# A change to a kernel

A Trainium2 kernel in Tile. Each change is traced through the code before it is run; then its result is given, and at the end why.

## The inputs

From the reference program:

~~~python
kernel_name = 'mk_cond_seq_d2_seqx_r2_6e005e'
~~~

The reference program's inputs, by name, type and shape:

~~~text
x: float32 [2, 2048, 512]
cond_1024: float32 [2, 512]
mask_BxSxSx11_ik0: int32 [2, 2048, 2048, 11]
L0_cond_Wq: float32 [512, 512]
L0_cond_bq: float32 [512]
L0_cond_Wk: float32 [512, 512]
L0_cond_bk: float32 [512]
L0_cond_Wv: float32 [512, 512]
L0_cond_bv: float32 [512]
L0_cond_Wo: float32 [512, 512]
L0_cond_bo: float32 [512]
L0_cond_Wln1: float32 [512, 1024]
L0_cond_bln1: float32 [1024]
L0_cond_Wln2: float32 [512, 1024]
L0_cond_bln2: float32 [1024]
L0_cond_W1: float32 [512, 2048]
L0_cond_b1: float32 [2048]
L0_cond_W2: float32 [2048, 512]
L0_cond_b2: float32 [512]
L1_cond_W_self: float32 [512, 1024]
L1_cond_b_self: float32 [512]
L1_cond_w_bias: float32 [11]
L1_cond_b_bias: float32 []
L1_cond_Wq: float32 [2, 512, 512]
L1_cond_bq: float32 [2, 512]
L1_cond_Wk: float32 [2, 512, 512]
L1_cond_bk: float32 [2, 512]
L1_cond_Wout: float32 [2, 16, 32, 512]
L1_cond_bout: float32 [2, 512]
~~~

## The kernel

This version passes the check below. Parts that the changes do not touch are left out, as marked.

~~~python
import math
from collections import deque
from contextlib import ExitStack, contextmanager
import concourse.bass as bass
import concourse.tile as tile
from concourse import mybir
from concourse.bass import ds, ts
from concourse.masks import make_identity
from concourse._compat import with_exitstack
F32 = mybir.dt.float32
F32R = mybir.dt.float32r
F16 = mybir.dt.float16
# ... lines 13 to 17 left out
PSUM = bass.MemoryType.PSUM
DRAM = bass.MemoryType.DRAM
P = 128
B, S, D = 2, 2048, 512
KC = D // P
H, HD = 16, 32
# ... lines 24 to 26 left out
NT = S // P
TB = 512
NTB = S // TB
# ... lines 30 to 33 left out
HM = H * M
NR = 4 * M
SCALE = 1.0 / math.sqrt(HD)
# ... lines 37 to 40 left out
EQ = 4
# ... lines 42 to 82 left out
        self.tile, self.writes, self.reads, self.all = tile, [], [], set()
        self.before = last.all if last is not None else ()
class Order:
# ... lines 86 to 91 left out
        self.tc, self.on, self.gate = tc, False, None
# ... lines 93 to 114 left out
        c, op.after = cost(engine, name, outs[0], ins, kw)
# ... lines 116 to 161 left out
    def flush(self):
# ... lines 163 to 187 left out
        while len(done) < len(self.ops):
            best = None
            for e, f in self.free.items():
# ... lines 191 to 194 left out
                if pend[e] and (not at or min(at) > pend[e][0][0]):
                    r = max(f, pend[e][0][0])
                    while pend[e] and pend[e][0][0] <= r + AHEAD:
                        r1, i, op = heapq.heappop(pend[e])
# ... lines 199 to 230 left out
        for op in done:
# ... lines 232 to 238 left out
            if op.behind is not None and op.engine == "POOL":
# ... lines 240 to 248 left out
def kind(engine, name, args, ins):
    if engine == "PE":
        wide = ins[0].dtype not in (F16, BF16)
        return F32 if wide else SHORT if math.prod(c for _, c in args[0].ap[1:]) < 128 else HALF
    if engine == "ACT" and name == "activation":
        f = args[2]
        return None if f in (AF.Identity, AF.Relu, AF.Square) else f
    return None
def shares_port(engine, name, out, ins, kw):
# ... lines 258 to 264 left out
    if name in ("tensor_copy", "tensor_scalar") and len(ours) == 1:
        return getattr(out.tensor, "space", None) != PSUM and kw.get("accum_out") is None
    return len(ours) > 1
def cost(engine, name, out, ins, kw):
# ... lines 269 to 274 left out
        after = total / row * (9 + row / 24.5) / 16
# ... lines 276 to 278 left out
    psum = any(getattr(a.tensor, "space", None) == PSUM for a in ins)
# ... lines 280 to 283 left out
    if engine == "ACT":
        return (52 if psum else 93) + 0.8325 * n + 93 * min(pointers, 1), 0.0
# ... lines 286 to 288 left out
    fast = name in ("tensor_copy", "tensor_scalar", "memset") and not psum
# ... lines 290 to 298 left out
class Slots:
    def __init__(self, order, pool, plan):
        self.order, self.pool, self.plan, self.turn = order, pool, plan, {}
    def __call__(self, tag, shape, dtype, name):
        ring = self.plan.get(tag, [tag])
        i = self.turn[tag] = self.turn.get(tag, -1) + 1
        slot = ring[i % len(ring)]
# ... lines 306 to 308 left out
def places():
    w = lambda *ranges: [f"w{i}" for a, b in ranges for i in range(a, b)]
    h = lambda *ranges: [f"h{i}" for a, b in ranges for i in range(a, b)]
    el = [f"el{i}" for i in range(4)]
    q = [f"q{i}" for i in range(3)]
    plan = {
# ... lines 315 to 318 left out
        "squares": ["l0"], "g_c": ["l1"], "g_b": ["l2"], "w2": ["vf0", "ab0", "el0", "el1"],
        "bnd": ["h9"], "mag": ["el3"], "part": ["eh2"], "mod_row": ["w9"],
        "va": w((2, 4), (0, 2)), "va_rest": ["l2", "l3"], "el": el,
        "ab": ["ab0", "ab1"], "sums": ["l0"], "os": ["l4", "l5"],
        "vs": w((4, 5)), "bv": ["vf1"], "bo": w((6, 7)), "qk2": w((15, 17)), "u2": ["h9"],
        "wg": w((5, 7)), "x": w((7, 9)), "uf": ["l1"], "ep": ["ep0", "ep1"],
        "m2": ["m2_0", "m2_1"], "m1": ["m1_0", "m1_1"], "tr": ["tr_0", "tr_1"],
        "m3": ["m3_0", "m3_1"], "mv": ["mv_0", "mv_1"], "rstd": ["rstd_0", "rstd_1"],
        "bn": ["bn_0", "bn_1"],
        "wo": [f"v{i}" for i in range(4)], "xr": ["vf0", "vf1"], "xr_a": ["vf0", "vf1"] + h((4, 6)), "ob": ["h8", "h9"],
# ... lines 329 to 334 stand in the diff
        "wbl": ["l0"], "ai": ["l1", "vf0", "vf1"], "af": ["l2"], "cv": ["l3"], "lab1": ["l4", "l5", "l6", "l7"],
        "cvt": ["v3"], "oo": ["v2"],
# ... lines 337 to 344 stand in the diff
@with_exitstack
def transformer_then_graph_attention(
    ctx, tc, x, condT, mask, Wq, bqC, Wk, bkC, Wv, bv, Wo, bo, Wln1, bln1C, Wln2, bln2C,
    W1, b1C, W2, b2, WselfN, WselfT, bselfC, brows, wbias, bbias, gWqT, gbqC, gWkT, gbkC,
    gWoutT, kmask, gmask, out,
):
    nc = tc.nc
    const = ctx.enter_context(tc.tile_pool(name="const", bufs=1))
    dram = ctx.enter_context(tc.tile_pool(name="dram", bufs=1, space=DRAM))
    sb_pool = ctx.enter_context(tc.tile_pool(name="slots", bufs=1))
    ps_pool = ctx.enter_context(tc.tile_pool(name="banks", bufs=1, space=PSUM))
    ident = const.tile([P, P], F32, name="ident", tag="ident")
    make_identity(nc, ident)
    order = Order(tc)
    T, V, A, G, Q = (Engine(order, n, e) for n, e in (
        ("PE", nc.tensor), ("DVE", nc.vector), ("ACT", nc.scalar), ("POOL", nc.gpsimd),
        ("SP", nc.sync)))
    sb = Slots(order, sb_pool, places())
    bank = Slots(order, ps_pool, {
        "up": ["s0", "s1", "s2", "av", "misc"], "late": ["av", "misc"], "st": ["s0", "s1", "s2"], "mx0": ["x0", "x1"],
        "mx1": ["x2"], "ph": ["x1", "x2", "av"], "gs": ["misc", "s0", "s1"], "gp": ["s2", "x0"],
        "pg": ["x1", "x2", "av"]})
    def fixed(shape, name, dtype=F32):
        return const.tile(shape, dtype, name=name, tag=name)
    def load(t, src):
        Q.dma_start(out=t, in_=src)
        return t
    def copy(eng, dst, src):
        if eng is A:
            A.copy(dst, src)
        elif eng is G:
            G.tensor_scalar(dst, src, 1.0, 0.0, ALU.mult, ALU.add)
        else:
            V.tensor_copy(dst, src)
    def split(hi, lo, src, eh, el):
        copy(eh, hi, src)
        el.tensor_tensor(lo, src, hi if hi.dtype == F16 else hi.bitcast(F32), ALU.subtract)
    def mm3(acc, lh, ll, rh, rl, start, stop):
        T.matmul(acc, lhsT=lh, rhs=rh, start=start, stop=False)
        T.matmul(acc, lhsT=lh, rhs=rl, start=False, stop=False)
        T.matmul(acc, lhsT=ll, rhs=rh, start=False, stop=stop)
    kpf = lambda w: w.rearrange("(k p) f -> p k f", p=P)
    eps = fixed([P, 1], "eps")
    G.memset(eps, EPS)
    mods = fixed([P, 2, 2 * KC, B], "mods")
    qb_c = fixed([P, B, KC, 2], "qb_c")
    gsum = fixed([P, B * NT], "gsum")
    qk_dram = [[dram.tile([2, D, S], F16, name=f"qk_{b}_{w}", tag=f"qk_{b}_{w}")
                for w in range(2)] for b in range(B)]
    ud_dram = [dram.tile([2, D, S // 2], F16, name=f"ud_{b}", tag=f"ud_{b}") for b in range(B)]
    h_dram = [[dram.tile([2, KC, P, TB], F32, name=f"h_{b}_{tb}", tag=f"h_{b}_{tb}")
               for tb in range(NTB)] for b in range(1)]
    v_dram = [dram.tile([S, H * VC], F16, name=f"v_{b}", tag=f"v_{b}") for b in range(B)]
    o_dram = [[dram.tile([S, P], F32, name=f"o_{b}_{g}", tag=f"o_{b}_{g}")
# ... lines 399 to 404 stand in the diff
    vmul_dram = dram.tile([1, D], F32, name="vmul_row", tag="vmul_row")
    cond_dram = dram.tile([B, D], F32, name="cond_row", tag="cond_row")
    row_dram = [dram.tile([P, 32], F16, name=f"row_{n}", tag=f"row_{n}") for n in range(4)]
    def load_x(b, tb, tag):
        return [load(sb(tag, [P, 2, D], F32, f"x_{b}_{tb}_{i}"),
                     x[b, tb * TB + i * TB // 2:tb * TB + (i + 1) * TB // 2, :]
                     .rearrange("(t p) f -> p t f", p=P)) for i in range(2)]
    order.on = True
    cond_t = load(fixed([P, KC, B], "cond_t"), condT)
    bln = [load(fixed([P, 2 * KC], f"bln{i}"), bc) for i, bc in enumerate((bln1C, bln2C))]
    bqk = fixed([P, 2, KC], "bqk")
    for i, src in enumerate((bqC, bkC)):
        load(bqk[:, i], src)
    x_first = [load_x(0, 0, "x_a")]
    w_ln = sb("raw", [P, KC, 2, D], F32, "w_ln")
    for k in range(KC):
        load(w_ln[:, k], Wln1[ts(k, P), :].rearrange("p (h f) -> p h f", h=2))
# ... lines 422 to 424 left out
    def load_qk(i, cols):
        for n, src in enumerate((Wq, Wk)):
            load(w_qk[i][:, n], kpf(src)[:, :, cols])
# ... lines 428 to 430 left out
    w_vr = load(sb("raw", [P, KC, D], F32, "w_v"), kpf(Wv))
    bv_b = load(sb("bv", [P, D], F32, "bv_b"), bv.partition_broadcast(P))
    x_first.append(load_x(0, 1, "x_a"))
    load_qk(1, slice(P, D))
    b1_c = load(fixed([P, NFC], "b1_c"), b1C)
    def modulation(i, oc, w, pm):
        for k in range(KC):
            T.matmul(pm[:, 0:B], lhsT=w(k), rhs=cond_t[:, k, :], start=(k == 0),
                     stop=(k == KC - 1))
        yield
        V.tensor_scalar(mods[:, i, oc, :], pm[:, 0:B], bln[i][:, oc:oc + 1],
# ... lines 442 to 454 left out
    for k in range(KC):
        for i in range(2):
            T.matmul(pr[i][0:B, :], lhsT=cond_t[:, k, :], rhs=w_ln[:, k, i, :], start=(k == 0),
                     stop=(k == KC - 1))
    mod_row = sb("mod_row", [B, 2, D], F32, "mod_row")
    A.copy(mod_row[:, 0], pr[0][0:B, :])
    V.tensor_copy(mod_row[:, 1], pr[1][0:B, :])
    pm = up()
    for oc in range(2 * KC):
        T.transpose(pm[:, oc * B:(oc + 1) * B], mod_row[:, oc // KC, ts(oc % KC, P)],
                    ident[0:B, 0:B])
    V.tensor_tensor(mods[:, 0], pm[:, 0:2 * KC * B].rearrange("p (o b) -> p o b", b=B),
                    bln[0].unsqueeze(2).to_broadcast([P, 2 * KC, B]), ALU.add)
    V.tensor_scalar(mods[:, 0, 0:KC], mods[:, 0, 0:KC], 1.0, None, ALU.add)
    squares = sb("squares", [P, 2 * KC * B], F32, "squares")
    V.tensor_tensor(squares, mods[:, 0].rearrange("p o b -> p (o b)"),
                    mods[:, 0].rearrange("p o b -> p (o b)"), ALU.mult)
# ... lines 472 to 479 left out
    def balance(g0, g1):
        bound = up()
        for g in range(g0, g1):
            w2 = sb("w2", [P, 2, KC, P], BF16, f"w2_{g}")
            A.activation(w2, raw_qk(g), AF.Square)
            for n in range(2):
                for k in range(KC):
                    T.matmul(bound[:, n * KC + g:n * KC + g + 1], lhsT=w2[:, n, k, :],
# ... lines 488 to 490 left out
        A.activation(bnd, bound[:, 0:2 * KC].rearrange("p (n g) -> p n g", n=2)[:, :, gs], AF.Sqrt,
                     scale=1024.0)
# ... lines 493 to 496 left out
        A.activation(mag[:, 1], mag[:, 0], AF.Sqrt)
# ... lines 498 to 503 left out
    def split_weights(n, g, tag):
        t = sb(tag, [P, 2, KC, P], F32R, f"w{n}_{g}")
        for i in range(2):
            k2 = slice(2 * i, 2 * i + 2)
            split(t[:, 0, k2], t[:, 1, k2], raw_qk(g)[:, n, k2], A, V if g == 0 and n else G)
        return t
    def store_weights(n, g, t):
        Q.dma_start(out=w_dram[n][g], in_=t.bitcast(F32).rearrange("p v k c -> p (v k c)"))
    w_first = [split_weights(n, 0, "wg_a") for n in range(2)]
    w_v, vmul = [], []
    def value_weights():
        bound = up()
        for i in range(2):
            w2 = sb("w2", [P, 2, D], BF16, f"w2_v{i}")
            A.activation(w2, w_vr[:, 2 * i:2 * i + 2], AF.Square)
            for k in range(2):
                T.matmul(bound, lhsT=g_b[:, 2 * i + k, :], rhs=w2[:, k, :], start=(i + k == 0),
                         stop=(i + k == 2))
        bnd = sb("bnd", [P, D], F32, "bnd")
        A.activation(bnd, bound, AF.Sqrt, scale=1024.0)
# ... lines 524 to 527 left out
        part = sb("part", [P, 2, D], I32, "part")
        V.tensor_scalar(part[:, 0], bnd.bitcast(I32), 0x7F800000, None, ALU.bitwise_and)
        V.tensor_scalar(part[:, 1], bnd.bitcast(I32), 0x7F800000, 0x7F800000, ALU.bitwise_xor,
                        ALU.bitwise_and)
        V.tensor_scalar(mag, part[:, 0].bitcast(F32), 2.0 ** -14, None, ALU.mult)
        Q.dma_start(out=vmul_dram, in_=mag[0:1])
        vmul.append(load(fixed([P, KC], "vmul"), vmul_dram.rearrange("o (g p) -> p (o g)", p=P)))
        V.tensor_scalar(bnd, part[:, 1].bitcast(F32), 2.0 ** 13, None, ALU.mult)
        V.tensor_tensor(bv_b, bv_b, bnd, ALU.mult)
        for v in range(2):
            w_v.append([sb("wv", [P, 2, D], F32R, f"wv_{v}_{i}") for i in range(2)])
        for k in range(KC):
            V.tensor_tensor(w_vr[:, k], w_vr[:, k], bnd, ALU.mult)
            split(w_v[0][k // 2][:, k % 2], w_v[1][k // 2][:, k % 2], w_vr[:, k], A, G)
# ... lines 542 to 548 left out
                yield
    def statistics(src, n, name, mv=None, rs=None):
        mv = sb("mv", [P, n, 2], F32, f"mv_{name}") if mv is None else mv
        rs = sb("rstd", [P, n], F32, f"rs_{name}") if rs is None else rs
        for i in range(n):
            st = sb("bn", [P, 6], F32, f"st_{name}_{i}")
            V.bn_stats(st, src(i))
            V.bn_aggr(mv[:, i, :], st)
            yield mv, rs
        A.activation(rs, mv[:, :, 1], AF.Sqrt, bias=eps)
# ... lines 559 to 565 stand in the diff
        else:
            mv, rs = stats
# ... lines 568 to 576 stand in the diff
            A.activation(pt, pt, AF.Identity, bias=mods[:, ln, KC + c, b:b + 1],
                         scale=mods[:, ln, c, b:b + 1])
            split(hi(c), lo(c), pt, A, V)
            yield HOLD if c == 0 else None
    whole, kept = [], {}
    def features(b, tb, p, name):
        if p:
            whole[:] = [sb(f"h{v}1", [P, KC, TB], F32R, f"h{v}_{b}_{tb}") for v in "hl"]
            return [[t[:, c] for c in range(KC)] for t in whole]
        return [[sb(f"h{v}{p}", [P, TB], F32R, f"h{v}_{b}_{tb}_{c}{name}") for c in range(KC)]
                for v in "hl"]
    def first_norm(b, tb, ps, xt, fast, to, stats=None):
        to[b, tb] = features(b, tb, tb % 2 if fast else 0, "")
        hi, lo = to[b, tb]
        yield from norm_block(ps, xt, 0, b, f"a{b}_{tb}", lambda c: hi[c], lambda c: lo[c],
                              stats)
        for v in range(2 if b == 0 else 0):
            if fast and tb % 2:
                Q.dma_start(out=h_dram[b][tb][v].rearrange("c p t -> p c t"), in_=whole[v].bitcast(F32))
            else:
                for c in range(KC):
                    Q.dma_start(out=h_dram[b][tb][v, c], in_=to[b, tb][v][c].bitcast(F32))
    def reload(b, tb, to, name):
        to[b, tb] = features(b, tb, 0, name)
        for c in range(KC):
            for v in range(2):
                Q.dma_start(out=to[b, tb][v][c].bitcast(F32), in_=h_dram[b][tb][v, c])
    def project(b, tb, ps, hi, lo, fast, groups=range(NG), values=True):
# ... lines 605 to 608 left out
        def product(operands):
# ... lines 610 to 612 left out
            pp = ps()
            for k in range(KC):
                lh, ll, rh, rl = operands(k)
                for v, (a, c) in enumerate(((lh, rh), (lh, rl), (ll, rh))):
                    T.matmul(pp, lhsT=a, rhs=c, start=(k == 0 and v == 0),
# ... lines 618 to 623 left out
        def scaled(w, g, pp):
            A.activation(pp, pp, AF.Identity, bias=bqk[:, w, g:g + 1], scale=qk_scale[:, w, g:g + 1])
        def finish_q(g, pp, dst):
            scaled(0, g, pp)
            o2 = sb("qk2", [P, 2, TB], F16, f"q2_{b}_{tb}_{g}")
            def one():
                split(o2[:, 0, :], o2[:, 1, :], pp, A, V)
                Q.dma_start(out=dst, in_=o2)
            side.append(one)
        def finish_k(g, pp, dst):
# ... lines 634 to 638 left out
            def one():
                A.copy(k1, first)
                split(o2[:, 0, :], o2[:, 1, :], pp, A, V)
                Q.dma_start(out=dst, in_=o2)
            def two():
                V.tensor_tensor(second, second, k1, ALU.subtract)
            def three():
                split(u2[:, 0], u2[:, 1], second, A, V)
                Q.dma_start(out=ud_dram[b][:, ts(g, P), ts(tb, TB // 2)]
                            .rearrange("v p t -> p v t"), in_=u2)
            side.extend((one, two, three))
        for g in groups:
            for w in range(2):
                if fast:
                    wg = w_first[w]
                else:
                    if len(groups) > 1 or (w, g) not in kept:
                        wg = kept[w, g] = sb("wg", [P, 2, KC, P], F32R, f"wg_{b}_{tb}_{g}_{w}")
                        Q.dma_start(out=wg.bitcast(F32).rearrange("p v k c -> p (v k c)"),
# ... lines 658 to 660 left out
                for pp in product(lambda k: (wgh[k], wgl[k], hi[k], lo[k])):
                    yield
                dst = qk_dram[b][w][:, ts(g, P), ts(tb, TB)].rearrange("v p t -> p v t")
                (finish_k if w else finish_q)(g, pp, dst)
                yield
        def finish_v(t, pp):
            vs = sb("vs_a" if fast else "vs", [P, H, VC], F16, f"vs_{b}_{tb}_{t}")
            v3 = pp.rearrange("p (h d) -> p h d", d=HD)
            def high():
                copy(A, vs[:, :, 1:1 + HD], v3)
                G.memset(vs[:, :, 0:1], 1.0)
            def low():
                V.tensor_tensor(vs[:, :, 1 + HD:VC], v3, vs[:, :, 1:1 + HD], ALU.subtract)
                Q.dma_start(out=v_dram[b][tb * TB + t * P:tb * TB + (t + 1) * P, :],
                            in_=vs.rearrange("p h c -> p (h c)"))
            side.extend((high, low))
        for t in range(4 if values else 0):
            for pp in product(lambda k: (hi[k][:, ts(t, P)], lo[k][:, ts(t, P)],
# ... lines 679 to 712 left out
    es, ehs, els, parts, ends = [], [], {}, {}, []
    def put(dst, src, low):
        for v, part in enumerate((0, 1, 0) if low == 1 else (0, 0, 1)):
# ... lines 716 to 740 left out
        T.matmul(mxs[m, c], lhsT=qst[n % 2][0:3 * HD, t // 8, t % 8 // 4, ts(t % 4, P)],
                 rhs=ust[0][:, n % 2, half] if c else kst[n % 3][0:3 * HD, half, :, 0:TB // 2],
                 start=True, stop=True)
# ... lines 744 to 752 left out
        V.tensor_tensor_reduce(out=sums, in0=mxs.pop((m, 0)), in1=mxs.pop(m), scale=1.0,
                               scalar=-3.4e38, op0=ALU.add, op1=ALU.max,
                               accum_out=m2s[n][:, t, half:half + 1])
# ... lines 756 to 760 left out
        A.activation(m3, m1, AF.Identity, bias=top_c, scale=-1.0 / ONE)
# ... lines 762 to 766 left out
        Q.dma_start(out=rd, in_=tr)
        Q.dma_start(out=qst[n % 2][3 * HD:KS, j].rearrange("v i t -> v (i t)")
                    .rearrange("v (j a c) -> v j a c", a=4, c=32),
                    in_=rd.rearrange("(a v j) c -> v j a c", a=4, v=4)[0:2])
# ... lines 771 to 773 left out
        T.matmul(sts[i], lhsT=kst[n % 3][:, kt // 8, kt % 8 // 4, ts(kt % 4, P)],
                 rhs=qst[n % 2][:, qb // 2, qb % 2], start=True, stop=True)
# ... lines 776 to 779 left out
    def exponents(i):
# ... lines 781 to 788 left out
        gates[u] = A.activation(es[u // EQ % 3][:, u % EQ, ts(i % 2, TB)], sts.pop(i), AF.Exp,
                                scale=SCALE)
# ... lines 791 to 795 left out
        G.dma_start(out=eh[:, 0:n], in_=e[:, 0:n])
    def low_parts(u):
# ... lines 798 to 801 left out
        el = els[u] = sb("el", [P, 2 * TB], F16, f"el_{u}")
# ... lines 803 to 805 left out
    def add(av, n, kt, hi, lo, start=False, stop=False):
# ... lines 807 to 829 left out
    def weigh(u):
# ... lines 831 to 837 left out
        eh, el = ehs[u // EQ % 3][:, u % EQ], els.pop(u)
# ... lines 839 to 847 left out
    def weighed(n, qb, av):
# ... lines 849 to 919 left out
    def output(ps, b, groups, bo_b, tail=""):
        ng = len(groups)
        def loaded(t):
            i, r = b * NTB + t // 4, ts(t % 4, P)
            ob = sb("ob" + tail, [P, ng, P], F32, f"ob_{b}_{groups[0]}_{t}")
            for k, g in enumerate(groups):
                Q.dma_start(out=ob[:, k, :], in_=o_dram[b][g][ts(t, P), :])
            xr = sb("xr" if b else "xr_a", [P, D], F32, f"xr_{b}_{groups[0]}_{t}")
            Q.dma_start(out=xr, in_=x[b, ts(t, P), :] if 0 in groups else x1_dram[i][r, :])
            return ob, xr
        new = loaded(0)
        yield
        for t in range(NT):
            i, r = b * NTB + t // 4, ts(t % 4, P)
            ob, xr = new
            pt = ps()
            for k in range(ng):
                T.transpose(pt[:, ts(k, P)], ob[:, k, :], ident)
            if 0 in groups:
                G.tensor_tensor(xr, xr, bo_b, ALU.add)
            pv = pt[:, 0:ng * P].rearrange("p (g t) -> p g t", g=ng)
            o2 = sb("oo2" + tail, [P, 2, ng, P], F32R, f"oo2_{b}_{groups[0]}_{t}")
            A.copy(o2[:, 0], pv)
            V.tensor_tensor(o2[:, 1], pv, o2[:, 0].bitcast(F32), ALU.subtract)
            if t + 1 < NT:
                new = loaded(t + 1)
            yield
            pp = ps()
# ... lines 948 to 953 left out
            Q.dma_start(out=x1_dram[i][r, :], in_=xr)
            yield
    def later_setup(ps):
        for oc in range(2 * KC):
            w = load(sb("ob", [P, KC, P], F32, f"wln2_{oc}"), kpf(Wln2)[:, :, ts(oc, P)])
            yield
            yield from modulation(1, oc, lambda k: w[:, k, :], ps())
        bself_c = load(fixed([P, KC], "bself_c"), bselfC)
        for b in range(B):
            G.tensor_copy(qb_c[:, b, :, 1], bself_c)
        for fc in range(KC):
            w = load(sb("ob", [P, KC, P], F32, f"wsq_{fc}"), kpf(WselfT[D:2 * D])[:, :, ts(fc, P)])
            yield
            pq = ps()
            for k in range(KC):
                T.matmul(pq[:, 0:B], lhsT=w[:, k, :], rhs=cond_t[:, k, :], start=(k == 0),
# ... lines 970 to 972 left out
        for b in range(B):
            pr = ps()
            for fc in range(KC):
                T.matmul(pr[0:2, ts(fc, P)], lhsT=qb_c[:, b, fc, :], rhs=ident, start=True,
# ... lines 977 to 979 left out
            Q.dma_start(out=cond_dram[b:b + 1], in_=row)
            yield
    gt_dram = [dram.tile([KC, P, D], F32, name=f"gt_{d}", tag=f"gt_{d}") for d in range(2)]
    gbq = fixed([P, 2, KC], "gbq")
    gy = fixed([P, 2, KC, B, 2], "gy")
    def folded_queries(ps):
        load(gbq, gbqC)
        ws = [load(sb("ws", [P, 2, D], F32, f"ws_{j}"),
                   WselfN[ts(j, 2 * P), :].rearrange("(c p) f -> p c f", p=P)) for j in range(2)]
        yield
        for d in range(2):
            for c in range(KC):
                w = load(sb("wq", [P, KC, P], F32, f"wq_{d}_{c}"), kpf(gWqT[d])[:, :, ts(c, P)])
                yield
                pk = ps()
                for fc in range(KC):
                    T.matmul(pk, lhsT=w[:, fc, :], rhs=ws[fc // 2][:, fc % 2], start=(fc == 0),
# ... lines 997 to 1001 left out
                Q.dma_start(out=gt_dram[d][c], in_=t)
                yield
                pk = ps()
                for fc in range(KC):
                    T.matmul(pk[:, 0:2 * B], lhsT=w[:, fc, :], rhs=qb_c[:, :, fc, :],
# ... lines 1007 to 1010 left out
                yield
    h2 = {}
    def second_norm(ps, i, xtag):
        xt = [load(sb(xtag, [P, 2, D], F32, f"x1_{i}_{j}"),
                   x1_dram[i][j * TB // 2:(j + 1) * TB // 2].rearrange("(t p) f -> p t f", p=P))
              for j in range(2)]
        yield
        hi, lo = h2[i] = [], []
        def new(to, name):
# ... lines 1020 to 1026 stand in the diff
        pair_scores(m, 1)
        pair_scores(m, 0)
        magnitude(m)
        largest(m)
    def early(n, j):
        for f in (load_differences, load_queries, load_keys):
            f(n, j)
    def beside(work, others, every):
        for i, _ in enumerate(work):
            if i % every == every - 1:
# ... lines 1037 to 1041 left out
    def norm(tb):
        xt = x_first[tb] if tb < 2 else load_x(0, tb, "x_a")
        return first_norm(0, tb, up, xt, True, h1)
    def some(tb, groups, values, ps=up):
        return project(0, tb, ps, *h1[0, tb], True, groups, values)
# ... lines 1047 to 1049 left out
    for _ in range(7):
# ... lines 1051 to 1062 left out
    for m in range(NT // 2):
# ... lines 1064 to 1069 left out
    for j in range(2):
        for m in range(NT // 2 if j == 0 else NT, NT + j * NT):
            first_largest(m)
        largest_rows(0, j)
    for i in range(3):
        es.append(sb(f"q{i}", [P, EQ, 2 * TB], F32, f"e_{i}"))
# ... lines 1076 to 1080 left out
    for i in range(3):
        ehs.append(sb(f"eh{i}", [P, EQ, 2 * TB], F16, f"eh_{i}"))
    for c in range(2):
        pair_scores(NU, 1 - c)
    def rest_of(b, groups):
        for tb in range(NTB):
            reload(b, tb, h1, f"_{groups[0]}")
            yield
            yield from project(b, tb, misc, *h1.pop((b, tb)), False, groups, False)
    mv1, rs1 = fixed([P, NT, 2], "mv_all"), fixed([P, NT], "rs_all")
    def second_statistics():
        for tb in range(NTB):
            xt = load_x(1, tb, "x")
            yield
            for i in range(4):
                st = sb("bn", [P, 6], F32, f"st_b_{tb}_{i}")
                V.bn_stats(st, xt[i // 2][:, i % 2, :])
                V.bn_aggr(mv1[:, tb * 4 + i, :], st)
                yield
    def second_batch():
        A.activation(rs1, mv1[:, :, 1], AF.Sqrt, bias=eps)
        V.reciprocal(rs1, rs1)
        for tb in range(NTB):
            xt = load_x(1, tb, "x")
            yield
            yield from first_norm(1, tb, misc, xt, False, h1,
                                  (mv1[:, tb * 4:tb * 4 + 4], rs1[:, tb * 4:tb * 4 + 4]))
            yield from project(1, tb, misc, *h1.pop((1, tb)), False)
    def to_half():
        yield from rest_of(0, (1,))
        others = second_statistics()
        for i, _ in enumerate(rest_of(0, (2, 3))):
# ... lines 1113 to 1115 left out
        for _ in others:
            pass
        yield from second_batch()
    def from_half():
        yield from later_setup(misc)
        yield from output_weights()
        bo_b = from_half.bo_b = load(sb("bo", [P, D], F32, "bo_b"), bo.partition_broadcast(P))
# ... lines 1123 to 1157 left out
                    t = sb("w16", [P, 2, 2, KC * 2 * P], F32R, f"w_{j}")
# ... lines 1159 to 1215 left out
    NCH = 2 * HM // P
# ... lines 1217 to 1223 left out
    def folded():
# ... lines 1225 to 1231 left out
        def spill(dst, shape, src, eh, el):
            n_f[0] += 1
            both = sb("fs", [shape[0], 2, *shape[1:]], F32R, f"fs_{n_f[0]}")
            for v in range(2):
                t = both[:, v]
                if v == 0:
                    hi = t
# ... lines 1239 to 1246 left out
        gate = fixed([P, B], "gate40")
        for b in range(B):
            V.tensor_scalar(gate[:, b:b + 1], gsum[:, b * NT:b * NT + 1], 0.0, None, ALU.not_equal)
            pt = misc()
            T.matmul(pt[0:1, 0:P], lhsT=gate[:, b:b + 1], rhs=ident, start=True, stop=True)
            V.tensor_copy(g40[0:1, b, :], pt[0:1, 0:M])
            x2t = fw(x2_dram[b * NTB][0:P, :])
            px = misc()
# ... lines 1255 to 1260 left out
        rows = [sb("fv", [2, D], F32, f"rows_{b}") for b in range(B)]
# ... lines 1262 to 1264 left out
        for fc in range(KC):
# ... lines 1266 to 1272 left out
            for b in range(B):
                T.matmul(pk[:, b * M:(b + 1) * M], lhsT=rows[b][:, ts(fc, P)],
# ... lines 1275 to 1277 left out
        for d in range(2):
            kbd = [sb("kbd", [P, B, 4, M], F32, f"kbd_{d}_{c}") for c in range(KC)]
            for c in range(KC):
                w = fw(kpf(gWkT[d])[:, :, ts(c, P)])
                pk = misc()
                for k in range(KC):
                    T.matmul(pk[:, 0:B * M], lhsT=w[:, k, :],
# ... lines 1285 to 1293 left out
            for k in range(KC):
                w = fw(gt_dram[d].rearrange("c p f -> p c f")[:, :, ts(k, P)])
                for half in range(2):
                    pk = misc()
                    for c in range(2):
                        T.matmul(pk[:, ts(c, B * NR)], lhsT=w[:, 2 * half + c, :],
# ... lines 1300 to 1302 left out
                    parts = [sb("fq", [P, B, 2, NR], F32R, f"fq_{n_f[0]}_{v}") for v in range(2)]
                    split(*parts, pk[:, 0:2 * B * NR].rearrange("p (c b x) -> p b c x", c=2, b=B),
                          A, V)
                    for b in range(B):
                        for v in range(2):
                            Q.dma_start(out=gq_dram[b][v][:, d * KC + k, ts(half, 2 * NR)]
                                        .rearrange("p (c x) -> p c x", c=2),
                                        in_=parts[v][:, b].bitcast(F32))
                    yield
            for b in range(B):
                pk = misc()
                for c in range(KC):
                    T.matmul(pk[0:2, ts(c, NR)], lhsT=gy[:, d, c, b, :],
# ... lines 1316 to 1319 left out
                Q.dma_start(out=uc_dram[b][:, d, :], in_=both)
                yield
            pk = misc()
            for k in range(KC):
                w = fv(gWoutT[d][ts(k, P), :])
                T.matmul(pk[0:B * M, :], lhsT=kv[:, k].rearrange("p b m -> p (b m)"), rhs=w,
                         start=(k == 0), stop=(k == KC - 1))
            both = sb("fs", [B * M, 2, D], F32R, f"gvf_{d}")
            split(both[:, 0], both[:, 1], pk[0:B * M, :], A, V)
            for b in range(B):
                for v in range(2):
                    Q.dma_start(out=gv_dram[b][v][:, d].rearrange("h m f -> m h f"),
# ... lines 1332 to 1335 left out
    def graph_weights():
        gm = load(fixed([P, NCH, HC], "gm"), gmask)
        for b in range(B):
            for c in range(NQ):
                if b == 0:
                    t = [weight([P, NB, HM], f"gq_{v}_{c}") for v in range(2)]
                elif c < 2:
                    if c == 0:
                        t4 = sb("w16", [P, 4, NB, HM], F32R, "gq_1")
# ... lines 1345 to 1348 left out
                for v in range(2):
                    u = slice(c * NB, min((c + 1) * NB, 2 * KC))
                    Q.dma_start(out=t[v][:, 0:u.stop - u.start].bitcast(F32),
                                      in_=gq_dram[b][v][:, u, :])
                    gq[b][v].append(t[v])
                yield
            if b == 0:
                for c in range(2):
                    for v in range(2):
                        t = weight([P, 2, D], f"wx_{v}_{c}")
                        Q.dma_start(out=t.bitcast(F32), in_=wx_dram[v][:, ts(c, 2), :])
                        wx.append(t)
                    yield
            if b == 0:
                t = [weight([P, NCH, HC, HD], f"gv_{v}") for v in range(2)]
            else:
                t = sb("w8", [P, 2, NCH, HC, HD], F32R, "gv_1")
                t = [t[:, v] for v in range(2)]
            for v in range(2):
                gc = load(sb("gc", [P, NCH, HD], F32, f"gc_{b}_{v}"),
                          gv_dram[b][v].rearrange("h d m f -> (h d m) f")
                          .rearrange("(c p) f -> p c f", p=P))
                V.tensor_tensor(t[v], gc.unsqueeze(2).to_broadcast([P, NCH, HC, HD]),
# ... lines 1372 to 1378 stand in the diff
    next(w_work)
    next(w_work)
    fold_work, graph_work = folded(), graph_weights()
    last_exp = gates[N - 1]
    g2_t = sb("g2", [P, 2, 2, TB], F32R, "g2")
    for i in range(B * NTB):
        hi, lo = h2.pop(i)
        nxt = second_norm(misc, i + 1, "x1") if i + 1 < B * NTB else None
        held = None
        gs = {}
        def mlp_out(fc):
            g2 = gs.pop(fc)
# ... lines 1391 to 1393 left out
        def residual(t):
            rt = load(sb("res", [P, D], F32, f"res_{i}_{t}"), x1_dram[i][ts(t, P), :])
            G.tensor_tensor(rt, rt, b2_b, ALU.add)
            return rt
        for fc in range(NFC):
# ... lines 1399 to 1402 left out
            for k in range(KC):
                mm3(ph, w1h[fc // 2][:, k, f], w1l[fc // 2][:, k, f], hi[k], lo[k],
                    k == 0, k == KC - 1)
            if fc == NFC - 1 and nxt is not None:
# ... lines 1407 to 1411 left out
            order.gate = last_exp
            last_gelu = A.activation(gf, ph, AF.Gelu, bias=b1_c[:, fc:fc + 1])
            order.gate = None
            g2 = gs[fc] = g2_t[:, fc % 2, 0], g2_t[:, fc % 2, 1]
            split(g2[0], g2[1], gf, V, V)
            if nxt is not None and held is None:
# ... lines 1418 to 1421 left out
            elif i <= NTB:
                for _ in range(2):
                    next(lab_work, None)
            elif i < B * NTB - 1:
                for _ in range(2):
                    next(fold_work, None)
            elif fc >= 4:
                next(graph_work, None)
        res = [residual(t) for t in range(4)]
        mlp_out(NFC - 2)
        mlp_out(NFC - 1)
        for t in range(4):
# ... lines 1434 to 1439 stand in the diff
                for _ in work:
                    pass
    def psum():
        n_up[0] += 1
        return bank("pg", [P, TB], F32, f"pg_{n_up[0]}")
# ... lines 1445 to 1453 stand in the diff
        Q.dma_start(out=rows[:, i], in_=brows[1 + i:2 + i].partition_broadcast(P))
    for i in range(2):
        G.tensor_add(r1, r1, rows[:, i])
    gate = fixed([P, B * NT], "gate")
# ... lines 1458 to 1464 stand in the diff
        b, t = i // NT, i % NT
# ... lines 1466 to 1481 stand in the diff
        b = i // NT
        w = sb("sc", [P, H, 2, M], F32, f"sc_{i}")
        for d in range(2):
            pa_ = bank("gs", [P, TB], F32, f"gs_{i}_{d}")
            for k in range(KC):
                u = d * KC + k
                mm3(pa_[:, 0:HM], xh[:, k, :], xl[:, k, :], gq[b][0][u // NB][:, u % NB, :],
                    gq[b][1][u // NB][:, u % NB, :], k == 0, k == KC - 1)
            V.tensor_tensor(w[:, :, d], pa_[:, 0:HM].rearrange("p (h m) -> p h m", m=M),
                            ct[:, d].rearrange("p (h m) -> p h m", m=M), ALU.add)
        G.tensor_tensor(w, w, oo[:, 0].unsqueeze(1).to_broadcast([P, H, 2, M]), ALU.mult)
        G.tensor_add(w, w, oo[:, 1].unsqueeze(1).to_broadcast([P, H, 2, M]))
# ... lines 1494 to 1496 left out
        G.tensor_sub(wf, wf, mx.unsqueeze(2).to_broadcast([P, 2 * H, M]))
        order.gate = last_gelu
        A.activation(wf, wf, AF.Exp)
        order.gate = None
# ... lines 1501 to 1504 left out
        return x2t, xh, xl, co, w
    def graph_outputs(i, x2t, xh, xl, co, w):
        b, t = i // NT, i % NT
        wth, wtl = wtt[i % 2 * 2], wtt[i % 2 * 2 + 1]
        wf = w.rearrange("p h d m -> p (h d m)")
        for c0, c1 in ((0, 3), (3, NCH)):
            pt = psum()
            for c in range(c0, c1):
                T.transpose(pt[:, ts(c - c0, P)], wf[:, ts(c, P)], ident)
            split(wth[:, c0:c1], wtl[:, c0:c1],
                  pt[:, 0:(c1 - c0) * P].rearrange("p (c t) -> p c t", t=P), A, V)
        pp = bank("gp", [P, TB], F32, f"gp_{i}")
        for k in range(KC):
            mm3(pp, xh[:, k, :], xl[:, k, :], wx[k // 2 * 2][:, k % 2, :],
                wx[k // 2 * 2 + 1][:, k % 2, :], k == 0, False)
        for c in range(NCH):
            f = slice(c * P // (2 * M) * HD, (c * P // (2 * M) + HC) * HD)
            mm3(pp[:, f], wth[:, c], wtl[:, c], *(gv[b][v][:, c].rearrange("p h f -> p (h f)")
                                                  for v in range(2)), False, c == NCH - 1)
        o = sb("o", [P, D], F32, f"o_{i}")
        V.tensor_tensor(co, pp, co, ALU.add)
# ... lines 1526 to 1538 stand in the diff
    import concourse.bacc as bacc
    from concourse.bass_utils import run_bass_kernel_spmd
    given = {k: np.asarray(v) for k, v in inputs.items()}
    f = lambda n: given["L0_cond_" + n]
    g = lambda n: given["L1_cond_" + n]
    cols = lambda a: np.ascontiguousarray(a.reshape(-1, P).T)
    f32 = np.float32
    kmask = np.zeros((P, 4), f32)
    row = np.arange(2 * HM).reshape(-1, P)
    gmask = (row[:, :, None] // (2 * M) == row[:, :1, None] // (2 * M) + np.arange(-(-P // (2 * M))))
    for h in range(4):
        kmask[h * HD:(h + 1) * HD, h] = 1
    args = {
# ... lines 1552 to 1557 left out
        "W1": f("W1"), "b1C": cols(f("b1")), "W2": f("W2"), "b2": f("b2"),
        "WselfN": g("W_self")[:, :D], "WselfT": g("W_self").T, "bselfC": cols(g("b_self")),
# ... lines 1560 to 1579 left out
~~~

## The check

Each version is built for the chip and then run in the instruction-level simulator with its race detector on. The run must end, and the outputs must be finite and agree with the reference within bounds. A version can fail by a data race, a semaphore race, a deadlock, NaN or inf, wrong values, a read of memory that it has not written, or a refusal by the build. The simulator fills memory that was never written with NaN and refuses most reads of bytes that still belong to an earlier tile. Tile gives a tile its slot at its first write; tiles of one tag take their slots in the order in which the code first writes them, while other ready work may be reordered; a deadlock over slots is found when the kernel is built. The race detector takes semaphore waits and drains, with what follows from them, as order. Queue order serves between TensorE's matmuls and transposes, except in the row-tile case below; on another engine it does not order a compute instruction's write after an earlier compute instruction's read, whatever the distance. It also counts as data races, when nothing orders them, two engines on one PSUM bank and 32-partition quadrant, reads included; two matmuls from different row tiles of one tiling mode into one bank and quadrant; and two Pool instructions in which different Q7 cores both read or both write the same 16 partitions, the cores being counted from each operand's start partition. A wait on an engine's compute instruction covers its earlier compute instructions. Most reads of SBUF or PSUM bytes last written under another tensor's name are refused, padding included.

## Change 1, to the kernel above

~~~diff
--- before.py
+++ after.py
@@ -329,6 +329,7 @@
         "oo2": w((15, 17)), "x1_a": w((7, 9)), "ob_b": ["l0"], "oo2_b": ["v2"],
         "w": w((4, 6), (7, 9), (2, 4), (14, 15), (11, 13), (9, 10), (15, 17), (10, 11), (13, 14),
                (0, 2)),
+        "turned": ["ep0", "ep1"], "x2h": w((6, 7), (0, 2)),
         "w8": ["eh0", "eh1"], "w16": q, "gh": h((0, 4), (8, 9)), "gl": h((4, 8), (9, 10)),
         "x1": ["v0", "v1"], "wr": ["ab0", "ab1"] + el[2:4], "gf": el[0:2],
         "g2": ["eh2"], "b2": w((6, 7)), "res": el[2:4] + ["ab0", "ab1"],
@@ -337,8 +338,8 @@
         "fw": ["vf0", "vf1"], "fv": ["ab0", "ab1"], "fs": ["v2"], "fq": ["l0", "l1", "l2", "l3"],
         "ws": w((4, 6)), "wq": h((0, 2)), "ft": h((2, 4)),
         "kbd": ["l4", "l5", "l6", "l7"], "gc": ["l4", "l5", "l6", "l7"], "kv": ["v3"], "kh": ["m1_0", "m1_1"],
-        "x2t": ["vf0", "vf1", "ab0", "ab1"], "oos": ["l0", "l1", "l2", "l3"], "sc": ["v0", "v1", "v2"],
-        "rw": ["v3"], "r1": ["h2"], "rows": ["v2"], "co": h((3, 4), (4, 8)),
+        "x2t": ["vf0", "vf1", "ab0", "ab1"] + el[0:2], "oos": ["l0", "l1", "l2", "l3"], "sc": [f"v{i}" for i in range(4)],
+        "rw": h((0, 2)), "r1": ["h2"], "rows": ["v2"], "co": h((3, 10)),
         "gmx": ["mv_0", "mv_1"], "gsm": ["tr_0", "tr_1"], "o": el[2:4],
     }
     return plan
@@ -399,6 +400,8 @@
                for g in range(NG)] for b in range(B)]
     x1_dram = [dram.tile([TB, D], F32, name=f"x1_{i}", tag=f"x1_{i}") for i in range(B * NTB)]
     x2_dram = [dram.tile([TB, D], F32, name=f"x2_{i}", tag=f"x2_{i}") for i in range(B * NTB)]
+    x2t_dram = [dram.tile([2, D, P], F32, name=f"x2t_{i}", tag=f"x2t_{i}") for i in range(B * NT)]
+    n2_dram = [dram.tile([D, TB], F32, name=f"n2_{i}", tag=f"n2_{i}") for i in range(B * NTB)]
     lab_dram = [dram.tile([P, 4 * M], F32, name=f"lab_{i}", tag=f"lab_{i}") for i in range(B * NT)]
     w_dram = [[dram.tile([P, 2 * KC * P], F32, name=f"w_{n}_{g}", tag=f"w_{n}_{g}")
                for g in range(NG)] for n in range(2)]
@@ -559,7 +562,21 @@
         V.reciprocal(rs, rs)
         yield mv, rs
     HOLD = "hold"
-    def norm_block(ps, xt, ln, b, name, hi, lo, stats=None):
+    n_turned = [0]
+    def turn(src, dst, parts=None):
+        n_turned[0] += 1
+        y = sb("turned", [P, D], F32, f"turned_{n_turned[0]}")
+        V.transpose(y, src)
+        to = [(y, dst)]
+        if parts is not None:
+            A.copy(parts.bitcast(F32R), y)
+            G.tensor_tensor(y.bitcast(F32R), y, parts, ALU.subtract)
+            to = [(parts, dst[0]), (y, dst[1])]
+        for src, dst in to:
+            for i in range(4):
+                Q.dma_start(out=dst[:, ts(i, 32)].rearrange("(j a) t -> a j t", a=32),
+                            in_=src[ts(i, 32)].rearrange("a (j t) -> a j t", t=32))
+    def norm_block(ps, xt, ln, b, name, hi, lo, stats=None, turned=None):
         if stats is None:
             for mv, rs in statistics(lambda t: xt[t // 2][:, t % 2, :], 4, name):
                 yield
@@ -568,9 +585,21 @@
         for t in range(4):
             r = xt[t // 2][:, t % 2, :]
             V.tensor_scalar(r, r, mv[:, t, 0:1], rs[:, t:t + 1], ALU.subtract, ALU.mult)
+            if turned is not None:
+                turn(r, turned[:, ts(t, P)])
             if t % 2:
                 yield
         for c in range(KC):
+            if turned is not None:
+                if c % 2 == 0:
+                    xn = load(sb("x1", [P, 2, TB], F32, f"xn_{name}_{c}"),
+                              turned[c * P:(c + 2) * P].rearrange("(c p) t -> p c t", p=P))
+                pt = xn[:, c % 2]
+                A.activation(pt, pt, AF.Identity, bias=mods[:, ln, KC + c, b:b + 1],
+                             scale=mods[:, ln, c, b:b + 1])
+                split(hi(c), lo(c), pt, A, V)
+                yield HOLD if c == 0 else None
+                continue
             pt = ps()
             for t in range(4):
                 T.transpose(pt[:, ts(t, P)], xt[t // 2][:, t % 2, ts(c, P)], ident)
@@ -1020,7 +1049,7 @@
             to.append(sb(name, [P, TB], F32R, f"{name}_{i}_{len(to)}"))
             return to[-1]
         yield from norm_block(ps, xt, 1, i // NTB, f"m{i}", lambda c: new(hi, "gh"),
-                              lambda c: new(lo, "gl"))
+                              lambda c: new(lo, "gl"), None, n2_dram[i] if xtag == "x1" else None)
     h1 = {}
     first = [(t, a) for t0 in (0, NT // 2) for a in range(2) for t in range(t0, t0 + NT // 2)]
     def first_largest(m):
@@ -1372,7 +1401,8 @@
                                 gm.unsqueeze(3).to_broadcast([P, NCH, HC, HD]), ALU.mult)
                 gv[b].append(t[v])
             yield
-    b2_b = load(sb("b2", [P, D], F32, "b2_b"), b2.partition_broadcast(P))
+    b2_t = sb("b2", [P, 2, D], F32, "b2_t")
+    b2_b = load(b2_t[:, 0], b2.partition_broadcast(P))
     out_work = output(misc, 1, (NG - 1,), None, "_b")
     lab_work = labels()
     w_work = mlp_weights()
@@ -1434,6 +1464,7 @@
             V.scalar_tensor_tensor(res[t], po[t], 0.0, res[t], ALU.add, ALU.add,
                                    accum_out=gsum[:, i * 4 + t:i * 4 + t + 1])
             Q.dma_start(out=x2_dram[i][ts(t, P), :], in_=res[t])
+            turn(res[t], x2t_dram[i * 4 + t], b2_t[:, 1])
         for j, work in ((0, out_work), (NTB, lab_work), (B * NTB - 2, fold_work),
                         (B * NTB - 1, graph_work)):
             if i == j:
@@ -1445,9 +1476,8 @@
     uc = [[load(sb("w", [P, 2 * HM], F32, f"uc_{b}_{r}"),
                 uc_dram[b][r:r + 1].rearrange("o d m -> o (d m)").partition_broadcast(P))
            for r in range(2)] for b in range(B)]
-    rw = sb("rw", [P, B, D], F32, "rw")
-    for b in range(B):
-        Q.dma_start(out=rw[:, b], in_=cond_dram[b:b + 1].partition_broadcast(P))
+    rw = [load(sb("rw", [P, D], F32, f"rw_{b}"), cond_dram[b:b + 1].partition_broadcast(P))
+          for b in range(B)]
     r1 = load(sb("r1", [P, D], F32, "r1"), brows[0:1].partition_broadcast(P))
     rows = sb("rows", [P, 2, D], F32, "rows")
     for i in range(2):
@@ -1458,7 +1488,9 @@
     V.tensor_scalar(gate, gsum, 0.0, None, ALU.not_equal)
     consts = sb("g2", [P, 3, 2, HM], F32, "consts")
     t = sb("w16", [P, 4, 2, KC, P], F32R, "x2h")
-    x2h = [t[:, j] for j in range(4)]
+    x2h = [t[:, j] for j in range(4)] + [sb("x2h", [P, 2, KC, P], F32R, f"x2h_{j}")
+                                         for j in range(4, 7)]
+    X2 = len(x2h)
     t = sb("w16", [P, 4, NCH, P], F32R, "wtt")
     wtt = [t[:, j] for j in range(4)]
     def graph_load(i):
@@ -1466,16 +1498,15 @@
         x2t = load(sb("x2t", [P, D], F32, f"x2_{i}"), x2_dram[i // 4][ts(i % 4, P), :])
         oo = sb("oos", [P, 2, 2, M], F32, f"oo2_{i}")
         Q.dma_start(out=oo.rearrange("p o d m -> p (o d m)"), in_=lab_dram[i])
-        px = psum()
-        for c in range(KC):
-            T.transpose(px[:, ts(c, P)], x2t[:, ts(c, P)], ident)
-        xh, xl = x2h[i % 4][:, 0], x2h[i % 4][:, 1]
-        split(xh, xl, px.rearrange("p (c t) -> p c t", c=KC), A, V)
+        xh, xl = (x2h[i % X2][:, v] for v in range(2))
+        for v, part in enumerate((xh, xl)):
+            Q.dma_start(out=part.bitcast(F32),
+                        in_=x2t_dram[i][v].rearrange("(c p) t -> p c t", p=P))
         ct = consts[:, i % 3]
         V.scalar_tensor_tensor(ct.rearrange("p d m -> p (d m)"), uc[b][0], gate[:, i:i + 1],
                                uc[b][1], ALU.mult, ALU.add)
         co = sb("co", [P, D], F32, f"co_{i}")
-        A.activation(co, rw[:, b], AF.Identity, scale=gate[:, i:i + 1])
+        A.activation(co, rw[b], AF.Identity, scale=gate[:, i:i + 1])
         G.tensor_add(co, co, r1)
         return x2t, oo, ct, co, xh, xl
     def graph_scores(i, x2t, oo, ct, co, xh, xl):
@@ -1526,13 +1557,13 @@
         V.scalar_tensor_tensor(o, co, 0.0, x2t, ALU.max, ALU.add)
         Q.dma_start(out=out[b, ts(t, P), :], in_=o)
     loaded, weighed = {}, {}
-    for i in range(B * NT + 3):
+    for i in range(B * NT + 4):
         if i < B * NT:
             loaded[i] = graph_load(i)
         if 1 <= i <= B * NT:
             weighed[i - 1] = graph_scores(i - 1, *loaded.pop(i - 1))
-        if i >= 3:
-            graph_outputs(i - 3, *weighed.pop(i - 3))
+        if i >= 4:
+            graph_outputs(i - 4, *weighed.pop(i - 4))
     order.flush()
 def kernel(**inputs):
     import numpy as np
~~~

### Trace

1. The diff in order.
- Plan: new tags `turned` on ep0 and ep1, `x2h` on `w((6, 7), (0, 2))` (w6, w0, w1). `x2t` gains el0 and el1, `sc` gains v3, `rw` moves to h0 and h1, `co` becomes h3 to h9.
- DRAM: `x2t_dram` (32 tiles of [2, D, P]) and `n2_dram` (8 tiles of [D, TB]).
- `turn`: a VectorE transpose, an optional f32r split, four DMAs per part. `norm_block` gains a path that reads `turned` back through tag `x1`.
- `second_norm` passes `n2_dram[i]` when `xtag == "x1"`.
- `b2_b` becomes half 0 of `b2_t` [P, 2, D]; half 1 is scratch for `turn`.
- The MLP end calls `turn(res[t], x2t_dram[i * 4 + t], b2_t[:, 1])`.
- `rw` becomes two tiles; `x2h` grows to 7 entries; `graph_load` loads xh and xl by DMA; the graph loop delays outputs by 4.

2. Does `turn` give a full transpose? The Trainium skill's VectorE page says that a DVE transpose works on 32x32 blocks only. So y[32i+a, 32j+t] = src[32i+t, 32j+a]. The DMA for i writes dst[32j+a, 32i+t] from y[32i+a, 32j+t], which is src[32i+t, 32j+a]. For i=0, 1, 2 and 3 this puts feature 32j+a in row 32j+a and token 32i+t in that column. All 512 x 128 elements are written once. The partition is dim 0 of the SBUF side. The values are right.

3. The split: `A.copy(parts.bitcast(F32R), y)` gives the high part, then `G.tensor_tensor(y.bitcast(F32R), y, parts, ALU.subtract)` writes the low part in place, element over the same element. All operands are in SBUF, so GpSimd is allowed. `parts` is shared by all 32 calls; the next copy must follow the DMAs that read it, and Tile tracks that WAR. `b2_b` is the other half, so it is not overwritten.

4. Is `b2_t` too large for w6? It is 2 x 512 x 4 = 4096 bytes. Tag `wg` on w5 and w6 holds [P, 2, KC, P] in F32R, also 4096. It fits. `turned` is 2048 bytes. `sc` with v3 holds another tile of the kind that v0 to v2 hold, and `xn` [P, 2, TB] equals the `x1` tile of 4096 bytes.

5. `norm_block` with `turned`: xt takes v0 and v1. V normalizes r and transposes it, four times, into columns ts(t, P). Then xn for c=0 takes v0, and for c=2 takes v1. All reads of xt come before in code (`turn(r, ...)`), so the slots can be released. The reload covers rows c*128 to (c+2)*128, all written by the turns. Does the next block lose parity? Each block makes four `x1` tiles on two slots, so it starts at v0 again. Closed.

6. `x2t_dram` is written at `turn(res[t], x2t_dram[i * 4 + t], ...)` for i=0..7 and t=0..3, thus 0 to 31, and read at `x2t_dram[i][v]` with "(c p) t -> p c t", which yields [P, KC, P], the shape of `part`. Writers come first in code. Closed.

7. Ring lengths for delay 4. At trip i, load i is made, scores i-1, outputs i-4. Live x2t: i-4 to i, five, in a ring of 6. `co`: five in 7. `sc`: i-4 to i-1, four in 4. `x2h`: five live, 7 entries. `wtt` is used only within outputs. These counts close.

8. Are w6, w0 and w1 free for x2h in the graph phase? w6 held `b2_t`, whose last access is the last `turn`, before the graph loop: free. w0 and w1 are also the last two of the ring of tag `w`: w4, w5, w7, w8, w2, w3, w14, w11, w12, w9, w15, w16, w10, w13, w0, w1, sixteen slots. `uc` is made by `sb("w", [P, 2 * HM], ...)`, four tiles. The graph weights come from `weight(...)`, whose definition is left out; that it draws tag `w` is an inference from the plan, where the only tags for weights are `w`, `w8` and `w16`, and the latter two are named directly.

9. Count of `weight` tiles in `graph_weights`. For b == 0: 2 per c for c in range(NQ); wx adds 2 x 2 = 4; gv adds 2. The `elif c < 2:` arm followed by further lines, and `min((c + 1) * NB, 2 * KC)`, suggest NQ = 3 and NB = 3: 6 + 4 + 2 = 12. For b = 1 the printed tiles are `w16` (gq_1) and `w8` (gv_1); the c = 2 case is in left-out lines. With the four `uc` tiles the total is at least 12 + 4 = 16.

10. Sixteen successive tiles on a ring of sixteen occupy every slot, wherever the ring stood after the MLP. So w0 and w1 each hold a graph tile. If the MLP used the ring once round, indices 12 to 15 are uc_0_0 on w10, uc_0_1 on w13, uc_1_0 on w0 and uc_1_1 on w1. Could the tile on w0 be finished by the time x2h_5 is written? `graph_load(5)` is the first write of x2h_5. uc_1 is read in `V.scalar_tensor_tensor(ct..., uc[b][0], ...)` only for i = 16 to 31. Any other tenant (gq and wx in scores or outputs, gv in outputs) is likewise read well past trip 5. So no tenant is finished.

11. Does the wait close a cycle? The DMA into x2h_5 needs slot w0, released after uc_1_0's last read, at i = 31. The first such read, at i = 16, writes `consts[:, 16 % 3]`, slot 1. That write follows the reads of ct for trip 13 on the same slot. Scores 13 need xh from x2h[13 % 7] = entry 6, on w1, which waits for uc_1_1, also read to trip 31. Thus scores 13 wait for trip 31's read, which waits, through consts, for scores 28, and that chain goes back through 25, 22, 19 and 16 to 13. The cycle is closed, and reordering cannot break it.

12. Could it appear as a stale read instead? `self.before = last.all` makes a new tile follow only those uses of the former one that were recorded before it, but Tile's release depends on all accessors. The late uses then have no legal place; the build finds a deadlock over slots rather than letting the bytes be replaced. How the build would report it is not visible.

13. Remaining changes: `rw` on h0 and h1, r1 on h2 and co on h3 to h9 are disjoint, and gh/gl tenants are dead by then. el0 and el1 for x2t follow gf, whose last use is in the MLP. ep0 and ep1 are not in the printed graph tags. These close.

14. Weighing: transpose, splits and other ring lengths hold. The one fault is x2h on w0 and w1 while `uc` and the graph weights fill all sixteen `w` slots; it follows from the order of code on every schedule, given that `weight` uses tag `w`. The forecast is a slot deadlock at build, with a refused stale read as the less likely form.

Verdict before the run: it deadlocks (chance of passing: 12 in 100).

### Result

The version deadlocked.

~~~text
DeadlockException: Deadlock detected!
Tile x2_7_9962 (needed by I-48193, InstDMACopy from kernel.py::234) is waiting for a slot of tag 'vf1' of pool 'slots' (bufs=1); all of that tag's slots are held by x2_1_9902.
Tile x2h_6_9897 (needed by I-47569, InstDMACopy from kernel.py::234) is waiting for a slot of tag 'w1' of pool 'slots' (bufs=1); all of that tag's slots are held by uc_1_1_9887.
Tile x2h_5_9896 (needed by I-47572, InstDMACopy from kernel.py::234) is waiting for a slot of tag 'w0' of pool 'slots' (bufs=1); all of that tag's slots are held by uc_1_0_9886.
Tile x2_10_9998 (needed by I-48491, InstDMACopy from kernel.py::234) is waiting for a slot of tag 'el0' of pool 'slots' (bufs=1); all of that tag's slots are held by x2_4_9926.
Tile oo2_8_9975 (needed by I-48171, InstDMACopy from kernel.py::234) is waiting for a slot of tag 'l0' of pool 'slots' (bufs=1); all of that tag's slots are held by oo2_4_9927.
Tile x2_8_9974 (needed by I-48206, InstDMACopy from kernel.py::234) is waiting for a slot of tag 'ab0' of pool 'slots' (bufs=1); all of that tag's slots are held by x2_2_9910.
Tile oo2_9_9987 (needed by I-48262, InstDMACopy from kernel.py::234) is waiting for a slot of tag 'l1' of pool 'slots' (bufs=1); all of that tag's slots are held by oo2_5_9939.
Tile x2_9_9986 (needed by I-48283, InstDMACopy from kernel.py::234) is waiting for a slot of tag 'ab1' of pool 'slots' (bufs=1); all of that tag's slots are held by x2_3_9918.
Tile oo2_10_9999 (needed by I-48340, InstDMACopy from kernel.py::234) is waiting for a slot of tag 'l2' of pool 'slots' (bufs=1); all of that tag's slots are held by oo2_6_9951.
Tile oo2_11_10011 (needed by I-48396, InstDMACopy from kernel.py::234) is waiting for a slot of tag 'l3' of pool 'slots' (bufs=1); all of that tag's slots are held by oo2_7_9963.
Tile x2_11_10010 (needed by I-48523, InstDMACopy from kernel.py::234) is waiting for a slot of tag 'el1' of pool 'slots' (bufs=1); all of that tag's slots are held by x2_5_9938.
[cut]
~~~

## Trying a fix

Step 11 found it: `x2h_5` and `x2h_6` wait on `w0` and `w1` for `uc_1_0` and `uc_1_1`, read until trip 31. The `x2_` and `oo2_` lines likely follow. The repair must supply five live entries without those slots: four in `w16`, one on `w6`.

~~~diff
--- before.py
+++ after.py
@@ -330,5 +330,5 @@
         "w": w((4, 6), (7, 9), (2, 4), (14, 15), (11, 13), (9, 10), (15, 17), (10, 11), (13, 14),
                (0, 2)),
-        "turned": ["ep0", "ep1"], "x2h": w((6, 7), (0, 2)),
+        "turned": ["ep0", "ep1"], "x2h": w((6, 7)),
         "w8": ["eh0", "eh1"], "w16": q, "gh": h((0, 4), (8, 9)), "gl": h((4, 8), (9, 10)),
         "x1": ["v0", "v1"], "wr": ["ab0", "ab1"] + el[2:4], "gf": el[0:2],
@@ -1490,5 +1490,5 @@
     t = sb("w16", [P, 4, 2, KC, P], F32R, "x2h")
     x2h = [t[:, j] for j in range(4)] + [sb("x2h", [P, 2, KC, P], F32R, f"x2h_{j}")
-                                         for j in range(4, 7)]
+                                         for j in range(4, 5)]
     X2 = len(x2h)
     t = sb("w16", [P, 4, NCH, P], F32R, "wtt")
~~~

`w6` is outside the ring of `w`, and `b2_t` is done with it before the graph loop. Loads i - 4 to i occupy exactly five entries; load i reuses the entry of i - 5, whose output stands one trip earlier. `X2` follows the list's length. No space is added. The remaining risks are that five leave no slack for reordering, and that the stopped build hid a fault in the new transposes or split. Chance of passing: 72 in 100.

The patched version passed the check.

The run confirms that five `x2h` entries, with none on `w0` or `w1`, end the wait; it was made in the simulator, not on a chip. Both hunks belong to one repair, and nothing printed shows a second fault behind it. The patch cures the fault for the check. It gives up the two spare entries, so a load can run less far ahead of the outputs. Moving `uc` off the ring of `w` is another place to mend, untried.

## Why change 1 failed

A tile keeps its slot until its last use, and a tile that comes later on that slot waits for it; the check's text gives the taking of a slot at the first write, and the message bears out the keeping. Where work needed to reach that last use itself needs the later tile, no order satisfies both. Before the change all four entries of `x2h` lay in one `w16` tile, so they shared no slot with the ring of tag `w`.

On a chip. The build stops while the instructions are being ordered, so no program exists and nothing reaches a chip.

The trace in hindsight. Steps 8, 10 and 11 decided it: the sixteen-slot count, the place of the `uc` tiles at the end of the ring, and reads that last to trip 31. Step 7's count of five live entries is the one that the patched version rests on.

Step 8 has a false reason: "the only tags for weights are `w`, `w8` and `w16`". The plan also has `wg`, `wo`, `wq` and `ws` for weights. Step 9's NQ = 3 and its total of 12 rest on left-out lines, as does the definition of `weight`; the result supports the position of `uc` in the ring, not each term. Step 12's doubt, deadlock or stale read, is settled by the message.

To carry over. When a change gives a new tag slots that another tag's ring already uses, list the last tenant of each shared slot and its last read, and compare it with the first write of the new tile. A tenant read until trip 31 cannot lend its slot to a tile first written at trip 5 when the work that leads to trip 31 needs that tile.
